# A change to a kernel

A Trainium2 kernel in raw Bass. Each change is traced through the code before it is run; then its result is given, and at the end why.

## The inputs

From the reference program:

~~~python
kernel_name = 'mk_xattn_seq_d1_seqx_r2_432b35'
~~~

The reference program's inputs, by name, type and shape:

~~~text
x: float32 [16, 256, 512]
ctx_1024: float32 [16, 256, 512]
fside_BxSx2_0: float32 [16, 256, 2]
fside_BxS2x2_0: float32 [16, 256, 2]
mask_BxS2_bf1: bool [16, 256]
L0_xattn_q_norm_g: float32 [512]
L0_xattn_q_norm_b: float32 [512]
L0_xattn_kv_norm_g: float32 [512]
L0_xattn_kv_norm_b: float32 [512]
L0_xattn_in_proj_w: float32 [1536, 512]
L0_xattn_in_proj_b: float32 [1536]
L0_xattn_out_proj_w: float32 [512, 512]
L0_xattn_out_proj_b: float32 [512]
L0_xattn_spatial_scale: float32 [16]
L0_xattn_spatial_offset: float32 [16]
L0_xattn_mlp_norm_g: float32 [512]
L0_xattn_mlp_norm_b: float32 [512]
L0_xattn_mlp_w1: float32 [2048, 512]
L0_xattn_mlp_b1: float32 [2048]
L0_xattn_mlp_w2: float32 [512, 2048]
L0_xattn_mlp_b2: float32 [512]
~~~

## The kernel

This version passes the check below. Parts that the changes do not touch are left out, as marked.

~~~python
import itertools
from contextlib import ExitStack
import concourse.bass as bass
from concourse import mybir
F32 = mybir.dt.float32
F16 = mybir.dt.float16
BF16 = mybir.dt.bfloat16
U8 = mybir.dt.uint8
ALU = mybir.AluOpType
ACT = mybir.ActivationFunctionType
AX = mybir.AxisListType
P = 128
# ... lines 13 to 21 left out
class Gate:
    def __init__(self, engine):
        self.engine, self.reached = engine, {}
    def wait_ge(self, sem, value):
        if value > self.reached.get(id(sem), 0):
            self.reached[id(sem)] = value
            self.engine.wait_ge(sem, value)
def due(slot, first, every, count):
    k, rest = divmod(slot - first, every)
    return (k,) if rest == 0 and 0 <= k < count else ()
def build_block(nc, x, ctx, tok_xy, q_xy, mask, w_qkv, w_o, w_1, w_2, cols, b_o, b_2, sp_scale, sp_offset, out, w2_dram):
    B, L, D = x.shape
    T = ctx.shape[1]
    H = sp_scale.shape[1]
    HD = D // H
    FF = w_1.shape[1]
    KT = D // P
    LC, TC = L // P, T // P
    HG, HPG = H // 4, 4
    MT = FF // P
# ... lines 42 to 45 left out
    assert (B, L, T, D, HD, KT, HG, MT) == (16, 256, 256, 512, 32, 4, 4, 16)
    es = ExitStack()
    with es:
        ARENA, ARENA_END = 16512, 229344
        at, top = {}, [ARENA]
        def sb(name, shape, dt, off=None):
            size = mybir.dt.size(dt)
            for n in shape[1:]:
                size *= n
            if off is None:
                off = top[0]
                top[0] += (size + 31) // 32 * 32
                assert top[0] <= ARENA_END, (name, top[0])
            at[name] = off
            return nc.alloc_sbuf_tensor_at(name, shape, dt, offset=off)
        SOFT_RING, NAT_RING, PT_RING, STACK_RING, DIST_RING, X1_RING, U_RING, HID_RING, W2_RING = 6, 4, 6, 2, 2, 6, 2, 2, 3
        CH, XT_RING, C_STAGES = 4, 3, 3
# ... lines 63 to 71 left out
        neg_max = sb("neg_max", [P, SOFT_RING, LC], F32)
        shift = sb("shift", [P, 6], F32)
        row_sum = sb("row_sum", [P, SOFT_RING, LC], F32)
# ... lines 75 to 81 stand in the diff
        norm2 = sb("norm2", [P, 13], F32)
        norm = sb("norm", [P, 13], F32)
        inv = sb("inv", [P, 13], F32)
# ... lines 85 to 87 left out
        factor = sb("factor", [P, 5], F32)
        up_scale = sb("up_scale", [P, 4], F32)
        w_2_scale = sb("w_2_scale", [P, 4], F32)
# ... lines 91 to 96 stand in the diff
        b_2_sb = sb("b_2", [P, D], F32)
        w_sec = [sb(f"w_{n}", [P, 2, KT, D], F16) for n in "qkvo"]
        w_1_sb = sb("w_1", [P, 2, KT, FF], F16)
        w_2_sb = sb("w_2", [P, W2_RING, 2, D], F16)
        raw = sb("raw", [P, 4, D], F32)
        x1_n = sb("x1_n", [P, D], F32)
        x_nat = sb("x_nat", [P, 2, 2, D], F16)
# ... lines 104 to 109 left out
        v_parts = sb("v_parts", [P, 2, TC, 2, D], F16)
        dist = sb("dist", [P, DIST_RING, LC, T], F32)
        attnT = sb("attnT", [P, 2, 2, HG, L], F16)
        x1 = sb("x1", [P, X1_RING, D], F32)
        h_nat = sb("h_nat", [P, 2, 2, D], F16)
        tok_rows = sb("tok_rows", [P, 2, T], F32, at["h_nat"])
        hT = sb("hT", [P, 2, 2, 2 * KT, P], F16)
        u = sb("u", [P, U_RING, CH, L], F32)
        hid = sb("hid", [P, HID_RING, CH, 2, L], F16)
# ... lines 119 to 125 stand in the diff
        row_q = sb("row_q", [1, D], F32, at["h_nat"] + 2 * D * 2)
        rows_1 = sb("rows_1", [P, D], F32, at["x1"] + (KT + 1) * D * 4)
        bias_v = sb("bias_v", [P, KT, P], F32, at["x1"] + KT * D * 4)
        mask_u8 = sb("mask_u8", [B, T], U8, at["x1"] + (KT + 1) * D * 4)
        cols_sq = sb("cols_sq", [P, cols.shape[1]], F32, at["x1"] + (KT + 1) * D * 4 + T)
        mask_row = sb("mask_row", [B, T], F16, at["x1"] + (KT + 1) * D * 4 + 2 * T)
        def bank(name):
            return es.enter_context(nc.psum_tensor(name, [P, 512], F32))
# ... lines 134 to 138 left out
        ps_down = [bank("ps_down0"), bank("ps_down1")]
        def sem(name):
            return es.enter_context(nc.semaphore(name))
        def sems(name, count):
            return [sem(f"{name}{i}") for i in range(count)]
        DMA = 16
        G_Q, B_Q, G_KV, B_KV, B_IN, G_M, B_M, B_1 = 0, 4, 8, 12, 16, 28, 32, 36
        SEC_Q, SEC_K, SEC_V, SEC_O = range(4)
        ITEM, GROUP, BATCH = 1, HPG, H
        W1, W2 = range(2)
        N_CHUNKS = MT // CH
# ... lines 150 to 158 left out
        N_STEPS = B * MT
        FIRST_SLOT, LAST_SLOT = -32, DOWN + N_STEPS + 4
        s_cols, s_small, s_bo, s_b2, s_mask, s_id = [sem(n) for n in ("s_cols", "s_small", "s_bo", "s_b2", "s_mask", "s_id")]
        s_raw, s_st, s_ag, s_ve, s_rs, s_ap = sems("s_raw", 4), sem("s_st"), sem("s_ag"), sem("s_ve"), sem("s_rs"), sem("s_ap")
        s_xhi, s_xlo, s_xt = sem("s_xhi"), sem("s_xlo"), sems("s_xt", 4)
        s_qk, s_qkhi, s_qklo, s_stack = sem("s_qk"), sem("s_qkhi"), sem("s_qklo"), sems("s_stack", STACK_RING)
        s_v, s_vhi, s_vlo = sem("s_v"), sem("s_vhi"), sem("s_vlo")
        s_xy, s_sq, s_d2, s_dist, s_mrow = sem("s_xy"), sem("s_sq"), sem("s_d2"), sem("s_dist"), sem("s_mrow")
        s_bias, s_score, s_max, s_exp, s_one, s_inv, s_phi, s_plo = [
            sem(n) for n in ("s_bias", "s_score", "s_max", "s_exp", "s_one", "s_inv", "s_phi", "s_plo")]
        s_pnorm, s_phi_odd = sem("s_pnorm"), sem("s_phi_odd")
        s_pt, s_pv, s_ahi, s_alo = sems("s_pt", PT_RING), sem("s_pv"), sem("s_ahi"), sem("s_alo")
        s_res, s_xbo, s_o, s_x1, s_xb2 = sems("s_res", X1_RING), sem("s_xbo"), sem("s_o"), sem("s_x1"), sem("s_xb2")
        s_hst, s_hag, s_hve, s_hrs, s_hap = [sem(n) for n in ("s_hst", "s_hag", "s_hve", "s_hrs", "s_hap")]
        s_hhi, s_hlo, s_ht = sem("s_hhi"), sem("s_hlo"), sems("s_ht", 2)
        s_m1, s_u, s_gelu, s_hidhi, s_hidlo, s_m2, s_out = [
            sem(n) for n in ("s_m1", "s_u", "s_gelu", "s_hidhi", "s_hidlo", "s_m2", "s_out")]
        s_w2, s_store = sems("s_w2_", W2_RING), sems("s_store", X1_RING)
        s_w, s_wk, s_wq, s_wc = sems("s_w", 2), sems("s_wk", KT), sems("s_wq", KT), [sems(f"s_wc{i}_", 2) for i in range(C_STAGES)]
        s_colsq, s_colsum, s_wsq, s_tot, s_mix, s_n2, s_pow, s_gs, s_cst = [
            sem(n) for n in ("s_colsq", "s_colsum", "s_wsq", "s_tot", "s_mix", "s_n2", "s_pow", "s_gs", "s_cst")]
# ... lines 180 to 186 stand in the diff
        BIAS_K, BIAS_Q, BIAS_V, BIAS_1 = 2, 4, 5, 6
        GS = list(itertools.accumulate((2, 4, 1, 2) + (1, 1, 1, 2) + (1, 1, 1, 1)))
        GS_ALL = GS[-1] + 2
# ... lines 190 to 193 left out
        ROW_K, ROW_Q, ROW_V, ROW_1 = 1, 2, 3, 4
# ... lines 195 to 204 left out
        def n_qk(G, which):
            return 2 * G + which + 1
        def n_stack(G):
# ... lines 208 to 213 stand in the diff
        for slot in range(FIRST_SLOT, LAST_SLOT):
            for tt in range(2):
                vo_uses += [("v", b, tt) for b in due(slot, V_PROJ[tt], BATCH, B)]
# ... lines 217 to 222 left out
            return {"v": (s_vlo, n_half(b, n)), "o": (s_x1, n_half(b, n))}[kind]
        x_rows = x.rearrange("b (c p) d -> (b c) p d", p=P)
        c_rows = ctx.rearrange("b (c p) d -> (b c) p d", p=P)
# ... lines 226 to 232 stand in the diff
        mask_kept = stack[97:97 + B, 0, 0, 0, :]
        def pair(which):
            return slice(2 * which, 2 * which + 2)
# ... lines 236 to 260 left out
        def qk_bias(G, which):
            sec = SEC_Q if which else SEC_K
            return bias_qkv[:, sec * KT + G % HG:sec * KT + G % HG + 1]
        def w_src(sec):
            src = w_o if sec == SEC_O else w_qkv[:, sec * D:(sec + 1) * D]
            return src.rearrange("(k p) n -> p k n", p=P)
        def c_half(n, half_of):
            if n < N_CHUNKS:
                rows = w_1[2 * half_of * P:(2 * half_of + 2) * P, n * D:(n + 1) * D]
            else:
                m = KT * (n - N_CHUNKS) + 2 * half_of
                rows = w_2[m * P:(m + 2) * P, :]
# ... lines 273 to 278 stand in the diff
            return w_2_sb[:, s % W2_RING, :, :].bitcast(F32).rearrange("p w n -> p (w n)")
        def sync_program(engine):
            e, gate = engine, Gate(engine)
# ... lines 282 to 284 left out
            def load_coordinates(b):
                gate.wait_ge(s_sq, 4 * b)
                gate.wait_ge(s_ht[0], DMA * (b - 2))
                e.dma_start(tok_rows[:], tok_xy[b:b + 1].to_broadcast([P, 2, T])).then_inc(s_xy, DMA)
            def stack_copies(G):
# ... lines 290 to 292 left out
                gate.wait_ge(s_id, ID_STACK)
# ... lines 294 to 297 left out
                if G % HG < STACK_RING:
                    gate.wait_ge(s_mkept, DMA)
                    src = mask_kept[b:b + 1, :].rearrange("p (o t) -> p o t", o=1).to_broadcast([1, HPG, T])
# ... lines 301 to 307 left out
            def bias_turn(sec):
                gate.wait_ge(s_row, AT[sec] + 1)
                e.dma_start(bias_qkv[:, sec * KT:(sec + 1) * KT], (row_q if sec == SEC_Q else row_kv)[:]).then_inc(s_rowd[sec], DMA)
            def bias_turn_1():
                gate.wait_ge(s_row, ROW_1)
                for c in range(N_CHUNKS):
                    e.dma_start(bias_1[:, c * CH:(c + 1) * CH], rows_1[32 * c:32 * c + 1, :]).then_inc(s_rowd_1, DMA)
# ... lines 315 to 325 left out
            def h_turn(b, tt):
                gate.wait_ge(s_hlo, n_half(b, tt))
                gate.wait_ge(s_m1, MT * (b - 1))
                gate.wait_ge(s_wlo, n_piece(2 * N_CHUNKS - 3, KT - 1))
                e.dma_start_transpose(hT[:, b % 2, tt, :, :], h_nat[:, tt, :, :].rearrange("p w d -> p (w d)")).then_inc(s_ht[tt], DMA)
            def load_residual(t):
# ... lines 332 to 334 left out
                if t >= KT:
                    gate.wait_ge(s_rowd_1, N_CHUNKS * DMA)
                gate.wait_ge(s_store[ring], DMA * (t // X1_RING))
                e.dma_start(x1[:, ring, :], x_rows[t]).then_inc(s_res[ring], DMA)
            def load_w2(s):
                ring = s % W2_RING
                gate.wait_ge(s_w2st[ring], DMA * ((MT - 1 - ring) // W2_RING + 1))
# ... lines 342 to 421 left out
        def tensor_program(engine):
            e, gate = engine, Gate(engine)
            def weight_bias(sec):
                gate.wait_ge(s_cols, DMA)
                b_ln = B_Q if sec == SEC_Q else B_KV
                if sec == SEC_V:
                    gate.wait_ge(s_row, ROW_K)
                for k in range(KT):
# ... lines 430 to 433 left out
                    mm = e.matmul(ps_bias[sec][0:1, :], cols_sb[:, b_ln + k:b_ln + k + 1], w_stage[sec][:, k, :],
                                  start=(k == 0), stop=(k == KT - 1))
                mm.then_inc(s_brow)
            def w1_bias(c, k):
                gate.wait_ge(s_wc[c % C_STAGES][k // 2], n_staged(c))
                mm = e.matmul(ps_bias_1[32 * c:32 * c + 1, :], cols_sb[:, B_M + k:B_M + k + 1], staged(c, k),
                              start=(k == 0), stop=(k == KT - 1))
                if k == KT - 1:
                    mm.then_inc(s_brow)
            def value_bias_out():
                gate.wait_ge(s_bcol, BIAS_V)
                gate.wait_ge(s_w[1], DMA)
                for k in range(KT):
                    mm = e.matmul(ps_down[0][:], bias_v[:, k, :], w_stage[SEC_O][:, k, :], start=(k == 0), stop=(k == KT - 1))
                mm.then_inc(s_brow_o)
            def column_totals():
                gate.wait_ge(s_colsum, 1)
                gate.wait_ge(s_id, ID_ONES)
                e.matmul(ps_tot[:, 0:13], one[:].to_broadcast([P, P]), sums[:, 0:13], start=True, stop=True).then_inc(s_tot)
# ... lines 453 to 459 stand in the diff
                elif w < AT_W1:
# ... lines 461 to 472 stand in the diff
                    for which, sec in ((0, SEC_K), (1, SEC_Q)):
                        for tt in range(LC):
                            gate.wait_ge(s_xt[2 * which + tt], DMA * (b + 1))
                        gate.wait_ge(s_qklo, n_qk(G, which) - 1)
                        gate.wait_ge(s_wlo, AT[sec] + 1)
                        for k in range(KT):
                            for wp, xp in PASSES:
                                last = (k, wp, xp) == (KT - 1,) + PASSES[-1]
                                mm = e.matmul(ps_qk[:, which * L:(which + 1) * L], w_sec[sec][:, wp, k, hg * P:(hg + 1) * P],
                                              xT_of(b, which)[:, :, xp * KT + k, :], start=(k, wp, xp) == (0, 0, 0), stop=last)
                                if last:
                                    mm.then_inc(s_qk)
                                yield
            def vo_project():
                for use in vo_uses:
# ... lines 488 to 495 left out
                    for k in range(KT):
                        for xp, wp in PASSES:
                            first, last = (k, xp, wp) == (0, 0, 0), (k, xp, wp) == (KT - 1,) + PASSES[-1]
                            if kind == "v":
                                mm = e.matmul(ps_vo[:], xT_of(b, 0)[:, tt, xp * KT + k, :],
                                              w_sec[SEC_V][:, wp, k, :], start=first, stop=last)
                            else:
                                mm = e.matmul(ps_vo[:], attnT[:, b % 2, xp, k, tt * P:(tt + 1) * P],
                                              w_sec[SEC_O][:, wp, k, :], start=first, stop=last)
                            if last:
                                mm.then_inc(s_v if kind == "v" else s_o)
                            yield
            def scores(i):
# ... lines 509 to 512 left out
                for lc in range(LC):
                    mm = e.matmul(ps_s[:, lc * T:(lc + 1) * T], stack[0:97, ring, j, query, lc * P:(lc + 1) * P],
                                  stack[0:97, ring, j, 1 - query, :], start=True, stop=True)
                mm.then_inc(s_score)
            def attend(G):
                b, hg = divmod(G, HG)
# ... lines 519 to 523 left out
                for n, (tc, pp, vp) in enumerate(rounds):
                    for j in range(HPG):
                        h = hg * HPG + j
                        mm = e.matmul(ps_pv[32 * j:32 * j + 32, 0:L], v_parts[:, b % 2, tc, vp, h * HD:(h + 1) * HD],
                                      pT[:, (4 * G + j) % PT_RING, pp * LC * TC + tc:(pp + 1) * LC * TC:TC, :],
                                      start=(n == 0), stop=(n == len(rounds) - 1))
                mm.then_inc(s_pv)
            def mlp_up(s):
                b, m = divmod(s, MT)
                for tt in range(LC):
                    gate.wait_ge(s_ht[tt], DMA * (b + 1))
                gate.wait_ge(s_wlo, n_piece(N_CHUNKS - 1, KT - 1))
# ... lines 536 to 538 left out
                for k in range(KT):
                    for wp, xp in PASSES:
                        mm = e.matmul(ps_up[s % 2][:, 0:L], w_1_sb[:, wp, k, m * P:(m + 1) * P], hT[:, b % 2, :, xp * KT + k, :],
                                      start=(k, wp, xp) == (0, 0, 0), stop=(k, wp, xp) == (KT - 1,) + PASSES[-1])
                mm.then_inc(s_m1)
            def mlp_down(s):
                b, m = divmod(s, MT)
                chunk, i = divmod(s, CH)
# ... lines 547 to 553 stand in the diff
                    for hp, wp in PASSES:
                        mm = e.matmul(ps_down[tt][:], hid[:, chunk % HID_RING, i, hp, tt * P:(tt + 1) * P], w_2_sb[:, s % W2_RING, wp, :],
                                      start=(m == 0 and (hp, wp) == PASSES[0]), stop=(m == MT - 1 and (hp, wp) == PASSES[-1]))
                mm.then_inc(s_m2)
            def clear_rows():
                e.matmul(ps_bias_1[:], w_sec[SEC_K][:, HI, 0, 0:P], w_sec[SEC_K][:, HI, 0, :], start=True, stop=True)
            def warm(count):
                gate.wait_ge(s_id, ID_FILL)
                for _ in range(count):
                    e.matmul(ps_pv[:], fill[:, 0, 0:P], fill, start=True, stop=True)
            def keep_busy(bank, count):
                if bank is ps_down[0]:
# ... lines 566 to 571 left out
            VO_FILL = 6
            qk, vo, vo_ready = qk_project(), vo_project(), 0
            for slot in range(FIRST_SLOT, LAST_SLOT + 1):
# ... lines 575 to 581 left out
                for sec, at_slot in ((SEC_K, -31), (SEC_Q, -29), (SEC_V, -3)):
# ... lines 583 to 588 left out
                for s in due(slot, UP, ITEM, N_STEPS):
                    mlp_up(s)
                for which in range(2):
                    for G in due(slot, QK_PROJ + 2 * which, GROUP, N_HG):
                        for _ in range(STEPS):
                            next(qk)
# ... lines 595 to 600 stand in the diff
                    vo_ready += STEPS * len(due(slot, V_PROJ[tt], BATCH, B))
                    vo_ready += STEPS * len(due(slot, O_PROJ[tt], BATCH, B))
                vo_done = min(VO_FILL, vo_ready)
                for _ in range(vo_done):
                    next(vo)
                vo_ready -= vo_done
                for G in due(slot, 9, GROUP, N_HG):
                    attend(G)
                for i in due(slot, UP, ITEM, N_ITEMS - 1 - UP):
# ... lines 610 to 616 stand in the diff
                    mlp_down(s)
        def scalar_program(engine):
            e, gate = engine, Gate(engine)
            def columns_square():
                gate.wait_ge(s_cols, DMA)
                e.activation(cols_sq[:], cols_sb[:], ACT.Square).then_inc(s_colsq)
            def quarter_squares(sec):
                for k in range(KT):
                    gate.wait_ge((s_wk if sec == SEC_K else s_wq)[k], DMA)
                    gate.wait_ge(s_wsq, KT * AT[sec] - KT + k + 1)
                    e.activation(square_out[:, k * D:(k + 1) * D], w_stage[sec][:, k, :], ACT.Square,
                                 accum_out=w_ssq[:, AT[sec], k:k + 1]).then_inc(s_wsq)
            def weight_square(sec):
                w = AT[sec]
                gate.wait_ge(s_w[sec - SEC_V], DMA)
# ... lines 632 to 643 stand in the diff
                gate.wait_ge(s_brow, AT[sec] + 1)
                if sec == SEC_V:
                    gate.wait_ge(s_rowd[SEC_K], DMA)
                e.activation(by_column((row_q if sec == SEC_Q else row_kv)[:]), ps_bias[sec][0:1, :].rearrange("p (m q) -> p m q", m=KT), ACT.Copy).then_inc(s_row)
            def bias_rows_1():
                gate.wait_ge(s_brow, 3 + N_CHUNKS)
                gate.wait_ge(s_mkept, DMA)
                gate.wait_ge(s_colsum, 1)
                e.activation(by_column(rows_1[0:97, :]), ps_bias_1[0:97, :].rearrange("p (m q) -> p m q", m=KT), ACT.Copy).then_inc(s_row)
            def weight_hi(sec, pieces):
                gate.wait_ge(s_gs, GAINED_Q if sec == SEC_Q else GS[AT[sec]])
# ... lines 655 to 657 left out
            def w1_hi(c, k):
                gate.wait_ge(s_gs, GS[AT_W1 + c])
                gate.wait_ge(s_wlo, 2)
                gate.wait_ge(s_brow, 2)
                e.activation(w_1_sb[:, HI, k, c * D:(c + 1) * D], staged(c, k), ACT.Copy, scale=gain_1[:, c, k:k + 1]).then_inc(s_whi)
            def w2_hi(s):
                c, m = divmod(s, CH)
                gate.wait_ge(s_gs, GS[AT_W2 + c])
                gate.wait_ge(s_w2st[s % W2_RING], DMA * (s // W2_RING))
                e.activation(w_2_sb[:, s % W2_RING, HI, :], staged(N_CHUNKS + c, m), ACT.Copy, scale=w_2_scale[:, c:c + 1]).then_inc(s_whi)
# ... lines 668 to 680 left out
            def exps(i):
                ring = i % SOFT_RING
                gate.wait_ge(s_one, (i - SOFT_RING) // 2 + 1)
                for lc in range(LC):
                    gate.wait_ge(s_max, 2 * i + lc + 1)
                    e.activation(soft[:, ring, lc, :], soft[:, ring, lc, :], ACT.Exp, scale=-1.0, bias=neg_max[:, ring, lc:lc + 1],
                                 accum_out=row_sum[:, ring, lc:lc + 1]).then_inc(s_exp)
# ... lines 688 to 703 left out
            def dist_square(b, c):
# ... lines 705 to 709 left out
                for lc in range(LC):
                    dst = (dist[:, b % DIST_RING, lc, :], sq[:, lc, :])[c]
                    col = (b * LC + lc) * 2 + c
                    e.activation(dst, tok_rows[:, c, :], ACT.Square, bias=q_neg[:, col:col + 1]).then_inc(s_sq)
# ... lines 714 to 717 left out
            def up_out(s):
# ... lines 719 to 721 left out
                gate.wait_ge(s_gs, GS[AT_W1 + 3])
                gate.wait_ge(s_bcol, BIAS_1)
                gate.wait_ge(s_wlo, n_piece(2 * N_CHUNKS - 2, KT - 1))
                e.activation(u[:, chunk % U_RING, i, :], ps_up[s % 2][:, 0:L], ACT.Identity, scale=up_scale[:, chunk % N_CHUNKS:chunk % N_CHUNKS + 1],
                             bias=bias_1[:, s % MT:s % MT + 1]).then_inc(s_u)
            def mlp_gelu(chunk):
                gate.wait_ge(s_u, CH * (chunk + 1))
                tile = u[:, chunk % U_RING, :, :]
                e.activation(tile, tile, ACT.Gelu).then_inc(s_gelu)
            for slot in range(FIRST_SLOT, LAST_SLOT + 1):
# ... lines 732 to 744 left out
                for i in due(slot, 0, ITEM, N_ITEMS):
# ... lines 746 to 749 left out
                for s in due(slot, UP, ITEM, N_STEPS):
# ... lines 751 to 754 left out
                for sec, at_slot in ((SEC_K, -26), (SEC_Q, -24), (SEC_V, 0)):
# ... lines 756 to 759 left out
                for sec, at_slot in ((SEC_K, -25), (SEC_Q, -20), (SEC_V, -3)):
                    if slot == at_slot:
                        weight_hi(sec, range(KT))
                for half_of in due(slot, 1, ITEM, 2):
                    weight_hi(SEC_O, range(2 * half_of, 2 * half_of + 2))
                for sec, at_slot in ((SEC_K, -31), (SEC_Q, -30)):
# ... lines 766 to 771 left out
                        weight_square(sec)
                for c in range(2):
                    if slot == -22:
# ... lines 775 to 782 stand in the diff
                    w2_hi(s)
                for chunk in due(slot, UP + CH - 1, CH, B * N_CHUNKS):
                    mlp_gelu(chunk)
                for b in after_first(slot, 2, 10):
                    dist_sqrt(b)
        def vector_program(engine):
            e, gate = engine, Gate(engine)
            def column_sums():
                gate.wait_ge(s_colsq, 1)
                e.tensor_reduce(sums[:, 0:13], cols_sq[:].rearrange("p (s k) -> p s k", k=KT), AX.X, ALU.add).then_inc(s_colsum)
            def mix_columns():
                gate.wait_ge(s_tot, 1)
                for n, (g, shift) in enumerate(((2, 3), (0, 1), (7, 8))):
# ... lines 796 to 805 stand in the diff
                else:
                    e.tensor_scalar(mine, square, TINY, None, ALU.max).then_inc(s_n2)
            def gains(w):
# ... lines 809 to 812 left out
                if w < AT[SEC_O]:
                    sec = {AT[s]: s for s in (SEC_K, SEC_Q, SEC_V)}[w]
                    g = G_Q if sec == SEC_Q else G_KV
                    e.tensor_scalar(gain[:, sec, :], cols_sb[:, g:g + KT], my_inv, W_SCALE, ALU.mult, ALU.mult).then_inc(s_gs)
                    if sec != SEC_V:
                        e.tensor_scalar(b_scale[:, sec:sec + 1], my_inv, A_SCALE, None, ALU.mult).then_inc(s_gs)
                elif w == AT[SEC_O]:
                    e.tensor_scalar(factor[:, 2:3], my_inv, W_SCALE_WIDE, None, ALU.mult).then_inc(s_gs)
                    e.scalar_tensor_tensor(out=factor[:, 3:4], in0=mine, scalar=1.0 / (A_SCALE * W_SCALE_WIDE),
                                           in1=norm[:, AT[SEC_V]:AT[SEC_V] + 1], op0=ALU.mult, op1=ALU.mult).then_inc(s_gs)
                elif w < AT_W2:
                    c = w - AT_W1
                    e.tensor_scalar(gain_1[:, c, :], cols_sb[:, G_M:G_M + KT], my_inv, W_SCALE_WIDE, ALU.mult, ALU.mult).then_inc(s_gs)
                    if c == N_CHUNKS - 1:
                        e.tensor_scalar(up_scale[:], norm[:, AT_W1:AT_W2], 1.0 / (H_SCALE * W_SCALE_WIDE), None, ALU.mult).then_inc(s_gs)
                else:
                    c = w - AT_W2
                    e.tensor_scalar(w_2_scale[:, c:c + 1], my_inv, W_SCALE_WIDE, None, ALU.mult).then_inc(s_gs)
            def score_factors():
                key, query = slice(AT[SEC_K], AT[SEC_K] + 1), slice(AT[SEC_Q], AT[SEC_Q] + 1)
                e.scalar_tensor_tensor(out=factor[:, 0:1], in0=norm[:, query], scalar=-SCORE_SCALE / A_SCALE ** 2,
                                       in1=norm[:, key], op0=ALU.mult, op1=ALU.mult).then_inc(s_gs)
                e.scalar_tensor_tensor(out=factor[:, 1:2], in0=inv[:, query], scalar=A_SCALE ** 2 / SCORE_SCALE,
                                       in1=inv[:, key], op0=ALU.mult, op1=ALU.mult).then_inc(s_gs)
            def hidden_norm():
                e.tensor_tensor(hid_norm[:, 0, :], norm[:, AT_W2:N_W], norm[:, AT_W1:AT_W2], ALU.mult).then_inc(s_n2)
                gate.wait_ge(s_n2, N_W + 1)
                e.tensor_tensor(hid_norm[:, 1, :], hid_norm[:, 0, :], hid_norm[:, 0, :], ALU.mult).then_inc(s_n2)
                gate.wait_ge(s_n2, N_W + 2)
                e.tensor_reduce(norm2[:, N_W:N_W + 1], hid_norm[:, 1, :], AX.X, ALU.add).then_inc(s_n2)
                gate.wait_ge(s_n2, N_W + 3)
                e.tensor_scalar(norm2[:, N_W:N_W + 1], norm2[:, N_W:N_W + 1], TINY, None, ALU.max).then_inc(s_n2)
            def hidden_scales():
# ... lines 846 to 848 left out
                e.tensor_scalar(hid_scale[:], norm[:, AT_W2:N_W], inv[:, N_W:N_W + 1], A_SCALE, ALU.mult, ALU.mult).then_inc(s_gs)
                e.tensor_scalar(factor[:, 4:5], norm[:, N_W:N_W + 1], 1.0 / (A_SCALE * W_SCALE_WIDE), None, ALU.mult).then_inc(s_gs)
            def small_negate():
                gate.wait_ge(s_small, 3 * DMA)
                e.tensor_scalar(q_neg[:], q_neg[:], -1.0, None, ALU.mult).then_inc(s_cst)
            def small_scale():
                gate.wait_ge(s_gs, GS[AT[SEC_Q]])
                e.tensor_scalar(scale_neg[:], scale_neg[:], factor[:, 1:2], -1.0, ALU.mult, ALU.mult).then_inc(s_cst)
                e.tensor_scalar(offset_sb[:], offset_sb[:], factor[:, 1:2], None, ALU.mult).then_inc(s_cst)
            def bias_column(sec):
                part = slice(sec * KT, (sec + 1) * KT)
                gate.wait_ge(s_rowd[sec], DMA)
                e.tensor_tensor(bias_qkv[:, part], bias_qkv[:, part], cols_sb[:, B_IN + sec * KT:B_IN + (sec + 1) * KT], ALU.add).then_inc(s_bcol)
                gate.wait_ge(s_bcol, 2 * AT[sec] + 1)
                gate.wait_ge(s_gs, GAINED_Q if sec == SEC_Q else GS[AT[sec]])
                e.tensor_scalar(bias_qkv[:, part], bias_qkv[:, part], b_scale[:, sec:sec + 1], None, ALU.mult).then_inc(s_bcol)
            def bias_v_spread():
                gate.wait_ge(s_rowd[SEC_V], DMA)
# ... lines 867 to 956 left out
            def attn_lo(G):
                b, hg = divmod(G, HG)
                gate.wait_ge(s_ahi, G + 1)
                e.scalar_tensor_tensor(out=attnT[:, b % 2, LO, hg, :], in0=ps_pv[:, 0:L], scalar=1.0 / P_SCALE, in1=attnT[:, b % 2, HI, hg, :],
                                       op0=ALU.mult, op1=ALU.subtract).then_inc(s_alo)
            def add_residual(b, tt):
# ... lines 963 to 967 left out
                e.scalar_tensor_tensor(out=tile, in0=ps_vo[:], scalar=factor[:, 3:4], in1=tile, op0=ALU.mult, op1=ALU.add).then_inc(s_x1)
            def h_stats(b, tt):
# ... lines 970 to 978 left out
                e.tensor_scalar(shift[:, 4 + tt:5 + tt], mean_var[:, 4 + tt, 0:1], -1.0, None, ALU.mult)
                e.tensor_scalar(var_eps[:, 4 + tt:5 + tt], mean_var[:, 4 + tt, 1:2], LN_EPS, H_SCALE ** -2, ALU.add, ALU.mult).then_inc(s_hve)
            def hid_lo(chunk):
                gate.wait_ge(s_hidhi, chunk + 1)
                e.scalar_tensor_tensor(out=hid[:, chunk % HID_RING, :, LO, :], in0=u[:, chunk % U_RING, :, :], scalar=hid_scale[:, chunk % N_CHUNKS:chunk % N_CHUNKS + 1],
                                       in1=hid[:, chunk % HID_RING, :, HI, :], op0=ALU.mult, op1=ALU.subtract).then_inc(s_hidlo)
            def mlp_out(t):
                tile = x1[:, t % X1_RING, :]
                gate.wait_ge(s_m2, MT * (t // 2 + 1))
                gate.wait_ge(s_xb2, t + 1)
                e.scalar_tensor_tensor(out=tile, in0=ps_down[t % 2][:], scalar=factor[:, 4:5], in1=tile, op0=ALU.mult, op1=ALU.add).then_inc(s_out)
            for slot in range(FIRST_SLOT, LAST_SLOT + 1):
                if slot == -31:
                    column_sums()
                for i in due(slot, 0, ITEM, N_ITEMS):
# ... lines 994 to 997 left out
                    norm_stats(b, n)
                    norm_aggregate(b, n)
                for b, which in at_pair(slot, (-29, -17), (-30, -28), (2, 4), (10, 15)):
# ... lines 1001 to 1006 stand in the diff
                    if slot == GAIN[w]:
                        gains(w)
# ... lines 1009 to 1016 left out
                if slot == -5:
                    bias_column(SEC_Q)
# ... lines 1019 to 1026 left out
                for tt in range(LC):
# ... lines 1028 to 1030 left out
                    for b in due(slot, DOWN + MT, BATCH, B):
                        mlp_out(2 * b + tt)
                for i in due(slot, 3, ITEM, N_ITEMS):
# ... lines 1034 to 1069 left out
        def gpsimd_program(engine):
            e, gate = engine, Gate(engine)
            def norm_root(w):
                gate.wait_ge(s_n2, w + 1 if w < N_W else N_W + 4)
                gate.wait_ge(s_id, ID_HALF)
                e.tensor_tensor(norm[:, w:w + 1], norm2[:, w:w + 1], half[:, 0, 0:1], ALU.pow).then_inc(s_pow)
            def norm_rstd(b, which):
                gate.wait_ge(s_ve, n_pair(b, which))
                gate.wait_ge(s_id, ID_HALF)
# ... lines 1079 to 1085 left out
            def norm_apply(b, n):
                gate.wait_ge(s_rs, n_pair(b, n // 2))
                e.tensor_scalar(raw[:, n, :], raw[:, n, :], shift[:, n:n + 1], rstd[:, n:n + 1], ALU.add, ALU.mult).then_inc(s_ap)
            def h_apply(b, tt):
# ... lines 1090 to 1093 left out
                e.tensor_scalar(x1_n[:], x1[:, t % X1_RING, :], shift[:, 4 + tt:5 + tt], rstd[:, 4 + tt:5 + tt], ALU.add, ALU.mult).then_inc(s_hap)
            def x_hi(b, n):
# ... lines 1096 to 1099 left out
                    gate.wait_ge(s_xt[n - 2], DMA * (b + 1))
                e.tensor_scalar(x_nat[:, n % 2, HI, :], raw[:, n, :], 1.0, 1.0, ALU.mult, ALU.mult).then_inc(s_xhi)
            def h_hi(b, tt):
# ... lines 1103 to 1109 stand in the diff
                d = dist[:, b % DIST_RING, :, :]
                e.tensor_tensor(d, d, sq[:], ALU.add).then_inc(s_d2)
            def p_normalise(i):
                ring = i % SOFT_RING
                gate.wait_ge(s_inv, i // 2 + 1)
                for lc in range(LC):
                    mine = e.tensor_scalar(soft[:, ring, lc, :], soft[:, ring, lc, :], row_inv[:, ring, lc:lc + 1], 1.0, ALU.mult, ALU.mult)
                mine.then_inc(s_pnorm)
            def p_hi(i):
# ... lines 1119 to 1122 left out
                for lc in range(LC):
                    mine = e.tensor_scalar(p_nat[:, nat, HI, lc, :], soft[:, ring, lc, :], row_inv[:, ring, lc:lc + 1], 1.0, ALU.mult, ALU.mult)
                mine.then_inc(s_phi)
            def bias_tile(i):
                b, h = divmod(i, H)
# ... lines 1128 to 1130 left out
                e.tensor_scalar(soft[:, i % SOFT_RING, :, :], dist[:, b % DIST_RING, :, :], scale_neg[:, h:h + 1], offset_sb[:, h:h + 1],
                                ALU.mult, ALU.add).then_inc(s_bias)
            def hid_hi(chunk):
                gate.wait_ge(s_gelu, chunk + 1)
                gate.wait_ge(s_m2, CH * (chunk - HID_RING + 1))
                gate.wait_ge(s_gs, GS_ALL)
                gate.wait_ge(s_wlo, n_piece(2 * N_CHUNKS - 1, KT - 1))
                e.tensor_scalar(hid[:, chunk % HID_RING, :, HI, :], u[:, chunk % U_RING, :, :], hid_scale[:, chunk % N_CHUNKS:chunk % N_CHUNKS + 1], 1.0,
                                ALU.mult, ALU.mult).then_inc(s_hidhi)
# ... lines 1140 to 1149 left out
            e.memset(one[:], 1.0).then_inc(s_id)
            e.memset(half[:, 0, :], 0.5).then_inc(s_id)
            e.memset(half[:, 1, :], -0.5).then_inc(s_id)
            gate.wait_ge(s_id, ID_HALF)
            e.memset(fill, 1.0).then_inc(s_id)
            gate.wait_ge(s_id, ID_FILL)
# ... lines 1156 to 1161 stand in the diff
                        norm_root(w)
                if slot == 32:
                    norm_root(N_W)
# ... lines 1165 to 1173 left out
                for i in due(slot, -2, ITEM, N_ITEMS):
                    bias_tile(i)
                for i in due(slot, 2, ITEM, N_ITEMS):
# ... lines 1177 to 1180 left out
                for w in range(AT_W1, N_W):
# ... lines 1182 to 1187 left out
                for chunk in due(slot, UP + CH, CH, B * N_CHUNKS):
# ... lines 1189 to 1197 left out
        block = es.enter_context(nc.Block())
# ... lines 1199 to 1203 left out
def kernel(**inputs):
# ... lines 1205 to 1209 left out
    B, L, D = x.shape
# ... lines 1211 to 1238 left out
~~~

## The check

Each version is built for the chip and then run in the instruction-level simulator with its race detector on. The run must end, and the outputs must be finite and agree with the reference within bounds. A version can fail by a data race, a semaphore race, a deadlock, NaN or inf, wrong values, a read of memory that it has not written, or a refusal by the build. The simulator fills memory that was never written with NaN and refuses most reads of bytes that still belong to an earlier tile.

## Change 1, to the kernel above

~~~diff
--- before.py
+++ after.py
@@ -75,7 +75,7 @@
         row_one = sb("row_one", [P, SOFT_RING, LC], F32)
         row_inv = sb("row_inv", [P, SOFT_RING, LC], F32)
         sums = sb("sums", [P, 17], F32)
-        ssq = sb("ssq", [P, 16], F32)
+        ssq = sb("ssq", [P, 8], F32)
         w_ssq = sb("w_ssq", [P, 2, KT], F32)
         mix = sb("mix", [P, 3], F32)
         bias_d = sb("bias_d", [P, 9], F32)
@@ -91,6 +91,8 @@
         hid_norm = sb("hid_norm", [P, 2, 4], F32)
         hid_scale = sb("hid_scale", [P, 4], F32)
         one = sb("one", [P, 1], F32)
+        mix_top = sb("mix_top", [P, 1], F32)
+        ident = sb("ident", [P, P], F32)
         bias_qkv = sb("bias_qkv", [P, 3 * KT], F32)
         bias_1 = sb("bias_1", [P, MT], F32)
         b_o_sb = sb("b_o", [P, D], F32)
@@ -119,7 +121,7 @@
         w_stage = [sb(f"w_stage{i}", [P, KT, D], F32, at["w_1"] + i * KT * D * 4) for i in range(4)]
         c_stage = [sb(f"c_stage{i}", [P, KT, D], F32, off) for i, off in enumerate((at["u"], at["hid"], at["hT"]))]
         square_out = sb("square_out", [P, KT * D], F32, at["x1"])
-        half_out = sb("half_out", [P, 2, D], BF16, at["h_nat"] + 2 * D * 2)
+        diag_out = sb("diag_out", [P, P], F32, at["h_nat"] + 2 * D * 2)
         mask_f32 = sb("mask_f32", [B, T], F32, at["x1"] + (KT + 1) * D * 4 + 4 * T)
         sq = sb("sq", [P, LC, T], F32, at["x1_n"])
         row_kv = sb("row_kv", [1, D], F32, at["x1"] + KT * D * 4)
@@ -180,7 +182,8 @@
         s_whi, s_wlo, s_w2st, s_invw, s_wh = sem("s_whi"), sem("s_wlo"), sems("s_w2st", W2_RING), sem("s_invw"), sem("s_wh")
         s_mkept, s_tv, s_brow, s_bcol, s_brow_o, s_bo_all = sem("s_mkept"), sem("s_tv"), sem("s_brow"), sem("s_bcol"), sem("s_brow_o"), sem("s_bo_all")
         s_row, s_rowd, s_rowd_1 = sem("s_row"), sems("s_rowd", 3), sem("s_rowd_1")
-        ID_ONES, ID_HALF, ID_FILL, ID_STACK = 1, 3, 4, 6
+        s_gram, s_spread, s_top = sem("s_gram"), sem("s_spread"), sem("s_top")
+        ID_ONES, ID_HALF, ID_FILL, ID_STACK, ID_EYE = 1, 3, 4, 6, 8
         AT = {SEC_K: 0, SEC_Q: 1, SEC_V: 2, SEC_O: 3}
         N_W, AT_W1, AT_W2 = 12, 4, 8
         WSQ = (KT, 2 * KT, 2 * KT + 1, 2 * KT + 2)
@@ -208,6 +211,7 @@
             return DMA * (HPG * (G // STACK_RING + 1) + G // HG + 1)
         def n_pt(i):
             return DMA * (i // PT_RING + 1)
+        GRAM = -2
         QK_PROJ = -7
         V_PROJ, O_PROJ, H_APPLY = (0, 4), (23, 25), (25, 27)
         vo_uses = []
@@ -226,7 +230,10 @@
         out_rows = out.rearrange("b (c p) d -> (b c) p d", p=P)
         ps_bias = {SEC_K: ps_down[0], SEC_Q: ps_down[1], SEC_V: ps_down[0]}
         ps_bias_1, ps_tot = ps_up[1], ps_up[0]
-        MIX = {0: 0, 1: 1, 2: 0, 4: 2, 5: 2, 6: 2, 7: 2}
+        MIX = {0: 0, 1: 1, 2: 0}
+        BIASED = (0, 1, 2, 4, 5, 6, 7)
+        gram_of = ps_tot[:, 128:256]
+        spread_of = ps_tot[:, 256:384]
         def of_tensor(w):
             return slice(13 + w, 14 + w)
         fill = attnT[:, 0, HI, 0:2, :]
@@ -273,6 +280,8 @@
             return rows.rearrange("(k p) n -> p k n", p=P)
         def staged(n, k):
             return c_stage[n % C_STAGES][:, k, :]
+        def upper_halves(n, k):
+            return staged(n, k).bitcast(BF16).rearrange("p (n two) -> p n two", two=2)[:, :, 1]
         def n_staged(n):
             return DMA * (n // C_STAGES + 1)
         def w2_stage(s):
@@ -453,7 +462,11 @@
             def total(w):
                 gate.wait_ge(s_mix, 4)
                 gate.wait_ge(s_n2, w)
-                factors = (mix[:, MIX[w]:MIX[w] + 1] if w in MIX else one[:]).to_broadcast([P, P])
+                if AT_W1 <= w < AT_W2:
+                    gate.wait_ge(s_top, 1)
+                    factors = mix_top[:].to_broadcast([P, P])
+                else:
+                    factors = (mix[:, MIX[w]:MIX[w] + 1] if w in MIX else one[:]).to_broadcast([P, P])
                 if w in (AT[SEC_V], AT[SEC_O]):
                     gate.wait_ge(s_wsq, WSQ[w])
                     squares = sums[:, of_tensor(w)]
@@ -461,12 +474,26 @@
                     gate.wait_ge(s_wsq, WSQ[w])
                     squares = w_ssq[:, w, :]
                 else:
-                    gate.wait_ge(s_wh, 2 * (w - AT_W1 + 1))
-                    squares = ssq[:, 2 * (w - AT_W1):2 * (w - AT_W1 + 1)]
+                    gate.wait_ge(s_wh, w - AT_W1 + 1)
+                    squares = ssq[:, w - AT_W1:w - AT_W1 + 1]
                 parts = squares.shape[-1]
                 for k in range(parts):
                     mm = e.matmul(ps_tot[:, of_tensor(w)], factors, squares[:, k:k + 1], start=(k == 0), stop=(k == parts - 1))
                 mm.then_inc(s_tot)
+            def mix_spread():
+                gate.wait_ge(s_mix, 4)
+                gate.wait_ge(s_id, ID_EYE)
+                e.matmul(spread_of, mix[:, 2:3].to_broadcast([P, P]), ident[:], start=True, stop=True).then_inc(s_spread)
+            def gram(n):
+                for half_of in range(2):
+                    gate.wait_ge(s_wc[n % C_STAGES][half_of], n_staged(n))
+                gate.wait_ge(s_wh, n)
+                for k in range(KT):
+                    rows = upper_halves(n, k)
+                    for q in range(KT):
+                        block = rows[:, q * P:(q + 1) * P]
+                        mm = e.matmul(gram_of, block, block, start=(k == 0 and q == 0), stop=(k == KT - 1 and q == KT - 1))
+                mm.then_inc(s_gram)
             def qk_project():
                 for G in range(N_HG):
                     b, hg = divmod(G, HG)
@@ -547,7 +574,7 @@
                 gate.wait_ge(s_hidlo, chunk + 1)
                 gate.wait_ge(s_w2[s % W2_RING], DMA * (s // W2_RING + 1))
                 gate.wait_ge(s_bo_all, 1)
-                gate.wait_ge(s_wh, 2 * N_CHUNKS * 2)
+                gate.wait_ge(s_wh, 2 * N_CHUNKS)
                 for tt in range(LC):
                     if m == 0:
                         gate.wait_ge(s_out, 2 * (b - 1) + tt + 1)
@@ -595,6 +622,10 @@
                 for w in range(N_W):
                     if slot == TOTAL[w]:
                         total(w)
+                if slot == -9:
+                    mix_spread()
+                for n in due(slot, GRAM, CH, 2 * N_CHUNKS):
+                    gram(n)
                 for step in due(slot, 1, ITEM, MT):
                     w1_bias(*divmod(step, CH))
                 for tt in range(2):
@@ -610,7 +641,7 @@
                     scores(UP + 1 + i)
                 if 0 <= slot < DOWN:
                     taken = 1 + (3 if due(slot, 9, GROUP, N_HG) else 0) + (6 if slot % 2 else 0) + (6 if slot >= UP else 0)
-                    taken += vo_done + (4 if due(slot, 1, ITEM, MT) else 0)
+                    taken += vo_done + (4 if due(slot, 1, ITEM, MT) else 0) + (5 if due(slot, GRAM, CH, 2 * N_CHUNKS) else 0)
                     taken += 16 if slot == 4 else 0
                     keep_busy(ps_pv if slot < 9 else ps_down[0], max(0, SLOT_STEPS - taken))
                 for s in due(slot, DOWN, ITEM, N_STEPS):
@@ -632,12 +663,6 @@
                 gate.wait_ge(s_wsq, WSQ[w - 1])
                 e.activation(square_out[:], w_stage[sec][:].rearrange("p k n -> p (k n)"), ACT.Square,
                              accum_out=sums[:, of_tensor(w)]).then_inc(s_wsq)
-            def half_square(n, half_of):
-                gate.wait_ge(s_wc[n % C_STAGES][half_of], n_staged(n))
-                gate.wait_ge(s_rowd[SEC_Q], DMA)
-                gate.wait_ge(s_wh, 2 * n + half_of)
-                e.activation(half_out[:], c_stage[n % C_STAGES][:, 2 * half_of:2 * half_of + 2, :], ACT.Square,
-                             accum_out=ssq[:, 2 * n + half_of:2 * n + half_of + 1]).then_inc(s_wh)
             def by_column(row):
                 return row.rearrange("p (q m) -> p m q", m=KT)
             def bias_row(sec):
@@ -775,8 +800,6 @@
                         dist_square(0, c)
                     for b in after_first(slot, -1 + c, 7 + c):
                         dist_square(b, c)
-                for step in due(slot, -3, 2 * ITEM, 2 * N_CHUNKS * 2):
-                    half_square(*divmod(step, 2))
                 for step in due(slot, 2, ITEM, MT):
                     w1_hi(*divmod(step, KT))
                 for s in due(slot, 18, ITEM, MT):
@@ -796,10 +819,20 @@
                     e.scalar_tensor_tensor(out=mix[:, n:n + 1], in0=ps_tot[:, shift:shift + 1], scalar=1.0 / D, in1=sums[:, g:g + 1],
                                            op0=ALU.mult, op1=ALU.add).then_inc(s_mix)
                 e.tensor_scalar(bias_d[:], ps_tot[:, 4:13], 1.0 / D, None, ALU.mult).then_inc(s_mix)
+            def mix_largest():
+                gate.wait_ge(s_spread, 1)
+                e.tensor_reduce(mix_top[:], spread_of, AX.X, ALU.max).then_inc(s_top)
+            def diagonal(n):
+                gate.wait_ge(s_gram, n + 1)
+                gate.wait_ge(s_id, ID_EYE)
+                gate.wait_ge(s_rowd[SEC_Q], DMA)
+                gate.wait_ge(s_wh, n)
+                e.scalar_tensor_tensor(out=diag_out[:], in0=gram_of, scalar=1.0, in1=ident[:], op0=ALU.mult, op1=ALU.mult,
+                                       accum_out=ssq[:, n:n + 1]).then_inc(s_wh)
             def square_norm(w):
                 gate.wait_ge(s_tot, w + 2)
                 mine, square = norm2[:, w:w + 1], ps_tot[:, of_tensor(w)]
-                if w in MIX:
+                if w in BIASED:
                     bias = {AT[s]: s for s in (SEC_K, SEC_Q, SEC_V)}.get(w, 5 + w - AT_W1)
                     gate.wait_ge(s_mix, 4)
                     e.tensor_scalar(mine, square, bias_d[:, bias:bias + 1], TINY, ALU.add, ALU.max).then_inc(s_n2)
@@ -1001,6 +1034,10 @@
                     norm_eps(b, which)
                 if slot == -30:
                     mix_columns()
+                if slot == -8:
+                    mix_largest()
+                for n in due(slot, GRAM + 1, CH, 2 * N_CHUNKS):
+                    diagonal(n)
                 for w in range(N_W):
                     if slot == NORM[w]:
                         square_norm(w)
@@ -1103,7 +1140,7 @@
                 gate.wait_ge(s_hap, n_half(b, tt))
                 gate.wait_ge(s_ht[tt], DMA * b)
                 if tt == 1:
-                    gate.wait_ge(s_wh, 2 * N_CHUNKS * 2)
+                    gate.wait_ge(s_wh, 2 * N_CHUNKS)
                 e.tensor_scalar(h_nat[:, tt, HI, :], x1_n[:], 1.0, 1.0, ALU.mult, ALU.mult).then_inc(s_hhi)
             def dist_sum(b):
                 gate.wait_ge(s_sq, 4 * b + 4)
@@ -1156,6 +1193,9 @@
             for ring in range(STACK_RING):
                 e.memset(stack[96:97, ring, :, query_side(ring), :], 1.0).then_inc(s_id)
             gate.wait_ge(s_id, ID_STACK)
+            e.memset(ident[:], 1.0).then_inc(s_id)
+            gate.wait_ge(s_id, ID_EYE - 1)
+            e.affine_select(ident[:], ident[:], pattern=[[-1, P]], compare_op=ALU.is_equal, fill=0.0, base=0, channel_multiplier=1).then_inc(s_id)
             for slot in range(FIRST_SLOT, LAST_SLOT + 1):
                 for w in range(AT_W1):
                     if slot == NORM[w]:
~~~

### Trace

1. The diff, in its order.
- `ssq` shrinks from 16 to 8 columns. `mix_top` [P,1] and `ident` [P,P] F32 are new.
- `half_out` gives way to `diag_out` [P,128] F32 at `h_nat + 2048`.
- Semaphores `s_gram`, `s_spread` and `s_top` are added, with `ID_EYE = 8` and `GRAM = -2`.
- `MIX` loses w = 4..7 and `BIASED` keeps the old keys. `gram_of` and `spread_of` are columns 128:256 and 256:384 of `ps_tot`, which is `ps_up[0]`.
- `upper_halves` gives a BF16 view of the staged chunk.
- `total` takes `mix_top` for w = 4..7 and one `ssq` column per chunk. `mix_spread` and `gram` are new on TensorE.
- `s_wh` waits of 16 become 8 in `mlp_down` and `h_hi`.
- `half_square` leaves ScalarE. `mix_largest` and `diagonal` join VectorE. GpSimd builds `ident`.

2. Space. Growth is 512 B for `ident` plus 32 B for `mix_top`, less 32 B from `ssq`. Several allocations are left out, so no total can be formed. The listed semaphores come to about 134 with the three new ones, under the 256 on the core, of which some are reserved.

3. Is `ident` ready and counted correctly? `s_id` is 1 after `one`, 3 after the two halves, 4 after `fill`, and 6 after two stack memsets. The memset of `ident` makes 7. The select waits for `ID_EYE - 1` = 7 and makes 8. Its affine value is p - j, kept where equal to 0 and filled with 0.0 elsewhere: the identity. `mix_spread` and `diagonal` both wait for 8. GpSimd does this before its slot loop, using SBUF only.

4. `mix_spread` at slot -9 waits `s_mix` 4, so `mix[:, 2]` is written. The matmul sums mix[p] * ident[p,j] over p, so every partition holds mix[j] across 128 columns. `mix_largest` waits `s_spread` 1 and takes the maximum along X, giving one value on all partitions. `total(w)` for w = 4..7 waits `s_top` 1. The step-0 stationary broadcast has the same form as the `one` broadcast, and the output is fp32 in PSUM.

5. Gram contents. `staged(n,k)` is [P,512] F32; viewed as BF16 it is [P,1024], and after the split `[:, :, 1]` picks the high half, the truncated bf16 value. A block is [P,128] with step 2. `block.T @ block` has sum_p w[p,j]^2 on its diagonal, accumulated over 4 k times 4 q = 16 matmuls. `start` is set only at (0,0). These are contiguous on TensorE, so no other `start` clears the bank's bits between them. Multiplying by `ident` and accumulating along the row puts one positive number per partition in `ssq[:, n]`. This rests on `accum_out` adding the outputs; the Trainium skill does not say which operation this instruction accumulates with.

6. Are values wrong because the row weighting is lost? Formerly row p was weighted by mix[p,2]; a column sum cannot be. The new total is mix_top times the Frobenius sum, plus `bias_d`. The norm is only a scale: `gain_1` multiplies by `my_inv`, `up_scale` multiplies by `norm[:, AT_W1:AT_W2]`, and `w_2_scale` is undone by `hid_scale` with `factor[:, 4:5]`. An altered norm cancels. Since mix_top is at least each mix[p], the weighting keeps a bound. Truncation lowers a square by under 2 percent, small beside fp16 margins. Closed by the `up_scale` line.

7. `s_wh` handshakes. gram(0) at slot -2 waits `s_wh` 0 and `s_wc[0]` at 16. diagonal(0) at vector slot -1 waits `s_gram` 1 and raises `s_wh` to 1. gram(3) at slot 10 waits `s_wh` 3, given by diagonal(2) at slot 7, and `s_wc[0]` at 32. gram(7) at slot 26 waits 7, and diagonal(7) at slot 27 makes 8. Both rewritten waits ask for 8. `total(4+n)` asks for n+1. A deadlock would come with `TOTAL[4+n]` at or before slot 4n-2. That table is left out, but the removed second half-square of chunk n sat at slot 4n-1, so earlier totals would have stalled behind ScalarE. Any unseen wait on `s_wh` cannot be judged.

8. Waits lost with `half_square`. It was ScalarE's wait on `s_wc` before `w1_hi` reads `staged(c,k)`. `w1_hi` still waits `GS[AT_W1 + c]`, given by `gains`, reached through norm, `total(4+c)`, `s_wh` c+1, `s_gram` c+1, and gram's waits on both halves. The landed data is therefore ordered before the read. `w2_hi` closes the same way through `GS[AT_W2 + c]`.

9. Can a stage be overwritten while gram reads it? Low pieces of chunk n follow its gains, hence gram(n). `h_turn` waits `n_piece(5, 3)` before filling `hT`, which is stage 2 and last held chunk 5. `up_out` waits `n_piece(6, 3)` before writing `u`, stage 0, chunk 6. `hid_hi` waits `n_piece(7, 3)` for stage 1. The reload waits are in left-out lines, but chunk n's low pieces cover gram(n) if they are what is awaited.

10. `diag_out` overlay. It covers 512 B at `h_nat + 2048`, the tt = 1 half. `row_q` shares these bytes; `diagonal` waits `s_rowd[SEC_Q]` 16, after the DMA out of `row_q`. `tok_rows` is 2 * 256 * 4 = 2048 B at `h_nat`, ending where `diag_out` begins. `h_hi` for tt = 1 waits `s_wh` 8. Successive diagonals wait `s_wh` n. Closed.

11. PSUM bytes. gram(n) overwrites what diagonal(n-1) read, ordered by `s_wh` n. Columns 13..24, 128:256 and 256:384 are disjoint. `mlp_up(0)` overwrites 0:256; lines 536 to 538 are left out, but anything that orders it after square_norm(11) also follows diagonal(7), because total(11) needs `s_wh` 8.

12. PSUM bank. The Trainium skill's page on PSUM says two engines on one bank and quadrant at once collide, even at disjoint columns. gram(n+1) has no wait of its own for square_norm(4+n), and total(2) has none of its own on `s_top`. Is an overlap likely? `w1_hi` of chunk n starts at slot 4n+2 and needs the gain, so the norm read probably belongs to slots 4n-1 to 4n+1, before gram(n+1) at 4n+2. No semaphore enforces this among `gram`'s own waits, so it stays a risk rather than a certainty. The exact slots are in left-out tables.

13. Operand legality. `diagonal` has one PSUM tensor input and one SBUF input on VectorE, with an SBUF output. `mix_largest` reads PSUM on VectorE. Both are allowed. TensorE reads BF16 operands from SBUF and writes 128 fp32 columns in one bank.

14. Weighing. No byte race, count mismatch or wrong scale is found in the printed lines. The riskiest new access is ScalarE's read of the staged chunk without its own DMA wait, closed by `gate.wait_ge(s_gs, GS[AT_W1 + c])` with gram's `s_wc` waits behind it. What remains is the bank sharing of step 12, then unseen `s_wh` waits and the accumulator's operation. The forecast is a pass.

Verdict before the run: it passes the check (chance of passing: 75 in 100).

### Result

The version failed with a data race.

~~~text
PsumBankConflict: PSUM bank conflict (core 0): DVE READ(ps_up0) and the earlier PE WRITE(ps_up0) both use PSUM bank 4, partitions 0-31, and nothing orders them: the earlier instruction is PE instruction #30 and engine DVE is only synchronized with PE instructions through #29.
Prior Instruction I-12008 :  PE Matmult wait:S[s_id]>=8 out=[dt.float32@ps_up0_set+256:[[512, 128], [1, 128]]] in=[dt.float32@ident_81_set:[[128, 128], [1, 128]], dt.float32@mix_66_set+2:[[3, 128], [0, 128]]] start_tensor_calc=True stop_tensor_calc=True tile_size=(128, 128) tile_position=(0, 0)  update:S[s_spread]++1
Current Instruction I-5340 : DVE TensorScalarPtr wait:S[s_tot]>=3 out=[dt.float32@norm2_68_set+1:[[13, 128], [1, 1]]] in=[dt.float32@ps_up0_set+14:[[512, 128], [1, 1]], dt.float32@bias_d_67_set:[[9, 128], [1, 1]], 0.00000000000000000001] op0=AluOpType.add reverse0=False op1=AluOpType.max reverse1=False apply_transpose=False is_tensor_scalar_addr=False is_scalar_tensor_tensor=False is_tensor_tensor_scan=False negate_second_output=False  update:S[s_n2]++1
~~~

## Trying a fix

Step 12 of the trace found this: `mix_spread`, PE #30, writes `ps_up0` in bank 4 while DVE's `square_norm(1)`, released by `s_tot` 3 at PE #29, reads column 14 there. The repair tried here orders `mix_spread`, `total` and `gram` behind the earlier DVE reads of the bank, `mix_largest` and `diagonal` included.

~~~diff
--- before.py
+++ after.py
@@ -463,4 +463,7 @@
                 gate.wait_ge(s_mix, 4)
                 gate.wait_ge(s_n2, w)
+                if w > AT[SEC_Q]:
+                    gate.wait_ge(s_top, 1)
+                gate.wait_ge(s_wh, sum(GRAM + 1 + CH * n <= min(TOTAL[w], NORM[w]) for n in range(2 * N_CHUNKS)))
                 if AT_W1 <= w < AT_W2:
                     gate.wait_ge(s_top, 1)
@@ -482,4 +485,5 @@
                 mm.then_inc(s_tot)
             def mix_spread():
+                gate.wait_ge(s_n2, AT[SEC_Q] + 1)
                 gate.wait_ge(s_mix, 4)
                 gate.wait_ge(s_id, ID_EYE)
@@ -489,4 +493,6 @@
                     gate.wait_ge(s_wc[n % C_STAGES][half_of], n_staged(n))
                 gate.wait_ge(s_wh, n)
+                gate.wait_ge(s_top, 1)
+                gate.wait_ge(s_n2, sum(max(TOTAL[w], NORM[w]) <= GRAM + CH * n for w in range(N_W)))
                 for k in range(KT):
                     rows = upper_halves(n, k)
~~~

`mix_spread` now follows `square_norm(1)`, and later totals follow `mix_largest`. The slot tables choose the remaining waits: where VectorE reads in the other order, its own wait on the newer matmul orders the read. The message shows `square_norm(1)` ahead of `mix_largest` and `total(2)` behind `mix_spread`, so a cycle there is unlikely. Risks are a deadlock through left-out table entries or waits, and a second fault hidden behind this one. A pass is more likely than not. Chance of passing: 68 in 100.

The patched version passed the check.

The run confirms that the printed waits satisfy the checker without deadlock; the patched version was not run on a chip. It cures the fault: `mix_spread` now waits until `square_norm(1)` has read. No run tested alone the added waits in `total` and `gram`, whose counts rest on left-out tables. "Step 12 of the trace found this" is too strong: that step named the bank rule, but never this pair.

## Why change 1 failed

The Trainium skill's page on PSUM gives the rule per bank and quadrant, whatever the columns: PE may not write there while VectorE reads, so a chain of waits must order the two.

The original totals had that chain in `gate.wait_ge(s_n2, w)`: `total(w)` cannot write until `square_norm(w-1)` has read. The change gave `mix_spread` only waits on `s_mix` 4 and `s_id` 8, and neither follows the read by `square_norm(1)`. The norm in turn waits only for `total(1)` on PE, so neither side waits for the other.

A chip would be exposed too: the skill page gives `PSUM_COLLISION` and wrong read data when the two accesses overlap in time. Whether they would overlap in this kernel was not run.

The trace in hindsight. Step 12 went wrong. It stated the bank rule and wrote that "No semaphore enforces this", then let likely slot timing reduce it to "a risk rather than a certainty", and step 14 forecast a pass. Slots fix only each engine's own issue order, and the checker asks for an ordering chain, not a likely time. The step also missed the reported pair: it tested `gram(n+1)` against `square_norm(4+n)` and `total(2)` against `mix_largest`, never `mix_spread` against `square_norm(1)`.

Comparing `total`'s `gate.wait_ge(s_n2, w)` with the two waits of `mix_spread` would have shown the gap. Steps 3 and 4 checked those waits only for data readiness, and step 11 compared only bytes in `ps_tot`; its disjoint columns are true but do not settle a bank. Step 14 was also wrong to call ScalarE's read of the staged chunk the riskiest new access: the new PE writes into the bank of `ps_tot` were.

The patched version keeps everything in `ps_up[0]` and adds waits of their own for both of step 12's pairs. `total(2)` waits for `s_top`. `gram(n+1)` waits on `s_n2` where the left-out tables put `square_norm(4+n)` first; otherwise the norm follows `diagonal(n+1)`, which waits for that `gram`.

To carry over. When a change puts a new matmul output into spare columns of a PSUM bank, check that a chain of waits orders the matmul, one way or the other, against every VectorE or ScalarE access to the same bank and quadrant. Disjoint columns and slot numbers on separate engines do not supply that order.
